# A change to a kernel

A Trainium2 kernel in Tile. Each change is traced through the code before it is run; then its result is given, and at the end why.

## The inputs

The reference program's inputs, by name, type and shape:

~~~text
L0_attn_hidden_states: float32 [2, 1024, 512]
L0_attn_Wq: float32 [512, 1024]
L0_attn_Wk: float32 [512, 1024]
L0_attn_Wv: float32 [512, 2048]
L0_attn_Wg: float32 [512, 2048]
L0_attn_Ws: float32 [512, 1024]
L0_attn_Wo: float32 [2048, 512]
L0_attn_g_norm_weight: float32 [128]
L0_ffn_w_router: float32 [2, 512]
L0_ffn_w_fc: float32 [2, 2048, 512]
L0_ffn_w_proj: float32 [2, 512, 2048]
~~~

## The kernel

This version passes the check below. Parts that the changes do not touch are left out, as marked.

~~~python
from contextlib import ExitStack
import concourse.bass as bass
import concourse.tile as tile
from concourse.ap import dram_disjoint_views
from concourse import mybir
from concourse.bass import ts
from concourse.masks import make_identity
from concourse._compat import with_exitstack
F32 = mybir.dt.float32
AF = mybir.ActivationFunctionType
ALU = mybir.AluOpType
AX = mybir.AxisListType
P = 128
B, T, D = 2, 1024, 512
NT = B * T // P
NBLK = B * T // 512
DC = D // P
NE, HID = 2, 2048
HQ = 512
NHQ = HID // HQ
H, DK, DV, M = 16, 64, 128, 64
HG = 4
NG = H // HG
NPR = HG // 2
NC = T // P
EPS = 1e-5
NSLOT = 17 * P
# ... lines 28 to 35 stand in the diff
    ctx: ExitStack,
    tc: tile.TileContext,
    x_in: bass.AP,
    w_fc: bass.AP,
    w_proj: bass.AP,
    w_router: bass.AP,
    w_q: bass.AP,
    w_ks: bass.AP,
    w_v: bass.AP,
    w_g: bass.AP,
    w_o: bass.AP,
    g_norm: bass.AP,
    out: bass.AP,
):
    nc = tc.nc
    PSUM = bass.MemoryType.PSUM
    const = ctx.enter_context(tc.tile_pool(name="const", bufs=1))
    large = ctx.enter_context(tc.tile_pool(name="large", bufs=14))
    wpool = ctx.enter_context(tc.tile_pool(name="wq", bufs=2))
    work = ctx.enter_context(tc.tile_pool(name="work", bufs=2))
    small = ctx.enter_context(tc.tile_pool(name="small", bufs=3))
    ps2 = ctx.enter_context(tc.tile_pool(name="ps2", bufs=2, space=PSUM))
    ps1 = ctx.enter_context(tc.tile_pool(name="ps1", bufs=1, space=PSUM))
    def token_rows(ph):
        return [large_tile([P, 4, ROW], f"x{ph}_{blk}") for blk in range(NBLK)]
    def large_tile(shape, name):
# ... lines 62 to 73 stand in the diff
    nc.gpsimd.memset(ones, 1.0)
    causal = const.tile([P, NPR, P], F32, tag="causal", name="causal")
    for h in range(NPR):
        nc.gpsimd.affine_select(
            out=causal[:, h, :],
            in_=ones,
            pattern=[[1, P]],
            compare_op=ALU.is_ge,
            fill=0.0,
            base=0,
            channel_multiplier=-1,
# ... lines 85 to 90 stand in the diff
    nc.vector.tensor_tensor(
        wd, wrow[:, :, :, 0].rearrange("p q c -> p c q"),
        wrow[:, :, :, 1].rearrange("p q c -> p c q"), ALU.subtract,
    )
    wd = wd.rearrange("p c q -> p (c q)")
    toki = const.tile([P, NT], mybir.dt.int32, tag="toki", name="toki")
    nc.gpsimd.iota(toki, pattern=[[P, NT]], base=0, channel_multiplier=1)
    tokid = const.tile([P, NT], F32, tag="tokid", name="tokid")
    nc.gpsimd.tensor_copy(tokid, toki)
    tili = const.tile([P, NT], mybir.dt.int32, tag="tili", name="tili")
# ... lines 101 to 113 stand in the diff
    gn = const.tile([P, 1], F32, tag="gn", name="gn")
    nc.sync.dma_start(out=gn, in_=g_norm)
    gnh = const.tile([P, 1], F32, tag="gnh", name="gnh")
    nc.vector.tensor_scalar(gnh, gn, 0.5, None, ALU.mult)
    sk_st, sv_st = [], []
    for b in range(B):
        sk = const.tile([P, NPR, 2 * M], F32, tag=f"sk{b}", name=f"sk{b}")
        sv = const.tile([P, NPR, 2 * DV], F32, tag=f"sv{b}", name=f"sv{b}")
        nc.gpsimd.memset(sk, 0.0)
# ... lines 123 to 128 stand in the diff
    x1_views = dram_disjoint_views(x1, NSLOT // P)
    out_views = dram_disjoint_views(out.rearrange("n p d -> (n p) d"), NSLOT // P)
    def load_w(src, name):
# ... lines 132 to 155 stand in the diff
        return small.tile(shape, dt, tag=tag, name=name, bufs=bufs)
    def load_expert(src, e, ck, name):
        t = large_tile([P, src.shape[2]], name)
        nc.sync.dma_start(
            out=t, in_=src[bass.ds(e * NHQ + ck, 1), :, :].rearrange("o p f -> p (o f)")
# ... lines 161 to 169 stand in the diff
            self.before = small_t([P, NT], "bef", f"bef{ph}")
            self.pos = small_t([P, NT], "pos", f"pos{ph}", mybir.dt.int32)
            self.own = small_t([P, NPASS], "own", f"own{ph}")
            self.seen = self.ranked = self.done = 0
        def feed(self):
            V, i = nc.vector, self.seen
            nm = f"{self.ph}_{i}"
            row = self.rows[i // 4][:, i % 4, :]
            st = small.tile([P, 6], F32, tag="bnst", name=f"bnst{nm}")
            V.bn_stats(st, row[:, 0:D])
            V.bn_aggr(row[:, D : D + 2], st)
            prod = work.tile([P, D], F32, tag="prod", name=f"pr{nm}", bufs=1)
            V.scalar_tensor_tensor(
                prod, row[:, 0:D], row[:, D : D + 1], wd, ALU.subtract, ALU.mult,
                accum_out=row[:, D + 2 : D + 3],
            )
            self.seen += 1
# ... lines 187 to 196 stand in the diff
            g = slice(i0, i0 + n)
            rows = self.rows[i0 // 4][:, i0 % 4 : i0 % 4 + n, :]
            nm = f"{ph}_{i0}"
            V.tensor_scalar(e1[:, g].unsqueeze(2), rows[:, :, D + 2 : D + 3], 0.0, None, ALU.is_lt)
            V.tensor_tensor_scan(
                run[:, g], ones[:, 0:n], e1[:, g],
                run[:, i0 - 1 : i0] if i0 else 0.0, ALU.mult, ALU.add,
            )
            V.tensor_tensor(before[:, g], run[:, g], e1[:, g], ALU.subtract)
# ... lines 206 to 213 stand in the diff
            V.tensor_tensor(self.pos[:, g], r0, r1, ALU.add)
            rstd = rows[:, :, D + 1 : D + 2]
            nc.scalar.activation(rstd, rstd, AF.Sqrt, bias=eps)
            V.reciprocal(rstd, rstd)
            for i in range(i0, i0 + n):
                nc.gpsimd.indirect_dma_start(
                    out=xs_views[i][:, :],
                    out_offset=bass.IndirectOffsetOnAxis(ap=self.pos[:, i : i + 1], axis=0),
                    in_=rows[:, i - i0, :],
# ... lines 223 to 246 stand in the diff
            nc.sync.dma_start(
                out=raw,
                in_=xs[bass.ds(self.first[ps], n * P), :].rearrange("(j p) f -> p j f", p=P),
            )
# ... lines 251 to 258 stand in the diff
            k = small_t([P, 1], "k", f"k{ph}")
# ... lines 260 to 270 stand in the diff
            V.tensor_scalar(f0, own[:, 0:1], float(self.passes[0] * P), None, ALU.mult)
            for j in range(1, NPASS):
                start = float(self.starts[j] * P + REGION)
                V.tensor_scalar(f1, f0, -1.0, start, ALU.mult, ALU.add)
                V.scalar_tensor_tensor(f[:, j : j + 1], f0, 2.0, own[:, j : j + 1], ALU.mult, ALU.mult)
                V.scalar_tensor_tensor(
                    f[:, j : j + 1], own[:, j : j + 1], -start, f[:, j : j + 1], ALU.mult, ALU.add
                )
                V.tensor_tensor(f[:, j : j + 1], f[:, j : j + 1], f1, ALU.add)
                if j < NPASS - 1:
                    V.scalar_tensor_tensor(
                        f0, own[:, j : j + 1], float(self.passes[j] * P), f0, ALU.mult, ALU.add
                    )
            V.tensor_scalar(tab[:, 2 : 2 + NPASS], own, -1.0, 1.0, ALU.mult, ALU.add)
            V.tensor_copy(tab[:, 3 + NPASS :], f[:, 1:])
            ld = nc.sync.value_load
            for e in range(NE):
                end = ld(tab[0:1, e : e + 1], min_val=e * REGION, max_val=e * REGION + NT * P)
                for t in range(1 + e):
                    nc.sync.dma_start(
                        out=xs_views[NT + e][bass.ds(end + t * P, P), :], in_=blank
                    )
            for j in range(1, NPASS):
                self.first.append(ld(
                    tab[0:1, 2 + NPASS + j : 3 + NPASS + j],
# ... lines 296 to 305 stand in the diff
            nc.vector.tensor_tensor(
                d.unsqueeze(2), raw[:, :, D + 1 : D + 2], raw[:, :, D + 2 : D + 3], ALU.mult
            )
            nc.vector.scalar_tensor_tensor(mw, d, -1.0, d, ALU.mult, ALU.min)
# ... lines 310 to 315 stand in the diff
                nc.vector.tensor_scalar(
                    xn, raw[:, j, 0:D], raw[:, j, D : D + 1], raw[:, j, D + 1 : D + 2],
                    ALU.subtract, ALU.mult,
                )
                tp = ps1.tile([P, DC, P], F32, tag="tr", name=f"lt{ph}_{ps}_{j}")
# ... lines 321 to 327 stand in the diff
            nc.scalar.activation(r, h, AF.Relu, scale=0.5)
            t = work.tile([P, n], F32, tag="sq", name=f"t{nm}")
            nc.vector.scalar_tensor_tensor(t, h, 0.5, r, ALU.mult, ALU.add)
            at = work.tile([P, n], F32, tag=A_TAGS[hc], name=f"a{nm}", bufs=3)
            nc.scalar.activation(at, t, AF.Square)
            return at
        def hidden(ps, ck, xT, wfc, a):
            n = PASSES[ps] * P
            for hc in range(HQ // P):
                nm = f"{ph}_{ps}_{ck}_{hc}"
                hp = ps2.tile([P, n], F32, tag="pj", name=f"hp{nm}")
                for dc in range(DC):
                    nc.tensor.matmul(
                        hp,
                        lhsT=wfc[:, dc * HQ + hc * P : dc * HQ + (hc + 1) * P],
                        rhs=xT[:, dc, :],
                        start=(dc == 0), stop=(dc == DC - 1),
                    )
                a.append(activate(hp, hc, nm))
                yield
        def token_sums(ps, xT):
            lo, hi = slice(0, 256), slice(256, 512)
            T = large_tile([P, 4, 2, 256], f"T{ph}_{ps}")
            V = nc.vector
            V.tensor_tensor(T[:, 0], xT[:, 0:2, hi], xT[:, 0:2, lo], ALU.subtract)
            V.tensor_tensor(T[:, 1], xT[:, 2:4, hi], T[:, 0], ALU.subtract)
            V.tensor_tensor(T[:, 2], xT[:, 2:4, hi], xT[:, 0:2, hi], ALU.subtract)
            V.tensor_tensor(T[:, 3], xT[:, 2:4, lo], T[:, 1], ALU.subtract)
            return T
        def weight_sums(ps, ck, wfc):
            w = wfc.rearrange("p (k d h) -> p k d h", k=2, d=2)
            lo, hi = slice(0, 256), slice(256, 512)
            S = large_tile([P, 4, 2, 256], f"S{ph}_{ps}_{ck}")
            G = nc.gpsimd
            G.tensor_tensor(S[:, 0], w[:, 0, :, hi], w[:, 1, :, hi], ALU.add)
            G.tensor_tensor(S[:, 1], S[:, 0], w[:, 0, :, lo], ALU.subtract)
            G.tensor_tensor(S[:, 2], w[:, 0, :, lo], w[:, 0, :, hi], ALU.subtract)
            G.tensor_tensor(S[:, 3], w[:, 1, :, lo], S[:, 1], ALU.subtract)
            return S
        def hidden_fast(ps, ck, xT, T, wfc, S, a):
            w = wfc.rearrange("p (k d h) -> p k d h", k=2, d=2)
            lo, hi = slice(0, 256), slice(256, 512)
            a += [None] * 4
            for q in range(2):
                nm = f"{ph}_{ps}_{ck}_{q}"
                first, second = ts(q, P), slice(256 + q * P, 256 + (q + 1) * P)
                U = ps2.tile([P, 256], F32, tag="pj", name=f"hU{nm}")
                V = ps2.tile([P, 256], F32, tag="pj", name=f"hV{nm}")
                C = ps1.tile([P, 256], F32, tag="st", name=f"hC{nm}")
                def product(bank, left, right, start):
                    for d in range(2):
                        nc.tensor.matmul(
                            bank, lhsT=left[:, d, :], rhs=right[:, d, :],
                            start=start and d == 0, stop=d == 1, skip_group_check=True,
                        )
                def keep(name):
                    t = work.tile([P, 256], F32, tag=name, name=f"{name}{nm}")
                    nc.scalar.copy(t, U)
                    return t
                hA = work.tile([P, 512], F32, tag="oT", name=f"hA{nm}")
                hB = work.tile([P, 512], F32, tag="oT", name=f"hB{nm}")
                product(U, w[:, 0, :, first], xT[:, 0:2, lo], True)
                p1 = keep("rC")
                product(V, S[:, 0, :, first], T[:, 0], True)
                product(C, w[:, 1, :, first], xT[:, 2:4, lo], True)
                nc.vector.tensor_tensor(hA[:, lo], C, p1, ALU.add)
                yield
                product(U, S[:, 1, :, first], T[:, 1], False)
                u2 = keep("e")
                yield
                product(U, S[:, 2, :, first], T[:, 2], False)
                u3 = keep("uT")
                nc.vector.tensor_tensor(hB[:, hi], V, u3, ALU.add)
                yield
                product(U, w[:, 1, :, second], T[:, 3], False)
                nc.scalar.copy(hB[:, lo], U)
                a[q + 2] = activate(hB, q + 2, nm + "b")
                yield
                product(V, S[:, 3, :, first], xT[:, 2:4, hi], False)
                nc.vector.tensor_tensor(hA[:, hi], V, u2, ALU.add)
                a[q] = activate(hA, q, nm + "a")
        def project(ps, ck, a, wp, ops, raw, mw):
            for j in range(PASSES[ps]):
                if ck == 0:
                    pool, tag = OP_TAGS[j]
                    ops.append(pool.tile([P, D], F32, tag=tag, name=f"op{ph}_{ps}_{j}"))
                for hc in range(HQ // P):
                    nc.tensor.matmul(
                        ops[j], lhsT=a[hc][:, ts(j, P)], rhs=wp[:, ts(hc, D)],
                        start=(ck == 0 and hc == 0), stop=(ck == NHQ - 1 and hc == HQ // P - 1),
                    )
                    yield
                if ck == NHQ - 1:
                    y = raw[:, j, 0:D]
                    nc.vector.scalar_tensor_tensor(
# ... lines 423 to 434 stand in the diff
        for ps in range(NPASS):
# ... lines 436 to 489 stand in the diff
                nc.tensor.matmul(
                    pj, lhsT=xT[u.blk][:, dc, ts(u.c % 4, P)], rhs=w[:, ts(dc, 512)],
                    start=(dc == 0), stop=(dc == DC - 1),
                )
            return pj
        def keys_slots(u):
            pj = project_tokens(u, u.wks, "pks")
            u.k = work.tile([P, HG * DK], F32, tag="k", name=f"k{u.nm}")
            nc.scalar.copy(u.k, pj[:, 0 : HG * DK])
            u.E = work.tile([P, HG * M], F32, tag="E", name=f"E{u.nm}", bufs=3)
            nc.vector.tensor_scalar(u.E, pj[:, HG * DK :], -32.0, 32.0, ALU.max, ALU.min)
            nc.scalar.activation(u.E, u.E, AF.Exp)
        def values(u):
            pj = project_tokens(u, u.wv, "pv")
            u.v = work.tile([P, HG * DV], F32, tag="v", name=f"v{u.nm}", bufs=3)
            nc.scalar.copy(u.v, pj)
        def gates(u):
            pj = project_tokens(u, u.wg, "pg")
            th = work.tile([P, HG * DV], F32, tag="th", name=f"th{u.nm}")
            nc.scalar.activation(th, pj, AF.Tanh, scale=0.5)
            u.sg = work.tile([P, HG * DV], F32, tag="sg", name=f"sg{u.nm}", bufs=3)
            nc.vector.scalar_tensor_tensor(u.sg, th, 1.0, pj, ALU.add, ALU.mult)
        def queries(u, prev):
            if u.c % 4:
                u.qT = prev.qT
                return
            u.qT = work.tile([P, NPR, 512], F32, tag="qT", name=f"qT{u.nm}")
            for pr in range(NPR):
                pj = ps2.tile([P, 512], F32, tag="pj", name=f"pq{u.nm}_{pr}")
                for dc in range(DC):
                    c0 = dc * HG * DK + pr * P
                    nc.tensor.matmul(
                        pj, lhsT=u.wq[:, c0 : c0 + P], rhs=xT[u.blk][:, dc, :],
                        start=(dc == 0), stop=(dc == DC - 1),
                    )
                nc.scalar.mul(u.qT[:, pr, :], pj, DK ** -0.5)
        def transpose_keys_slots(u):
            tp = ps1.tile([P, 2 * NPR, P], F32, tag="tr", name=f"tk{u.nm}")
# ... lines 528 to 532 left out
        def masked_products(u, name, lT, rT):
            m = work.tile([P, HG, P], F32, tag="msk", name=f"{name}{u.nm}", bufs=3)
            for j in range(2):
                r = slice(j * 64, (j + 1) * 64)
                pp = ps2.tile([P, NPR, P], F32, tag="at", name=f"{name}p{u.nm}_{j}")
# ... lines 538 to 558 left out
            op = ps1.tile([P, NPR, P], F32, tag="ok", name=f"ok{u.nm}")
# ... lines 560 to 573 left out
        def slot_softmax(u):
            tp = ps1.tile([P, HG, M], F32, tag="st", name=f"ts{u.nm}")
# ... lines 576 to 587 left out
        def update_key_state(u):
            if u.c == NC - 1:
                return
            sp = ps1.tile([P, NPR, 2 * M], F32, tag="st", name=f"skp{u.nm}")
# ... lines 592 to 596 left out
            for j in range(2):
                r, m = slice(j * DK, (j + 1) * DK), ts(j, M)
                st = sk_st[u.b][r, :, m]
# ... lines 600 to 603 left out
        def transpose_u(u):
            tp = ps1.tile([P, NPR, P], F32, tag="tr", name=f"tu{u.nm}")
# ... lines 606 to 609 left out
            u.uT = work.tile([P, NPR, P], F32, tag="uT", name=f"uT{u.nm}")
# ... lines 611 to 613 left out
        def outputs(u):
            op = ps1.tile([P, HG, DV], F32, tag="ov", name=f"ov{u.nm}")
            for pr in range(NPR):
# ... lines 617 to 622 left out
                for h in (2 * pr, 2 * pr + 1):
                    nc.tensor.matmul(
                        op[:, h, :], lhsT=u.Bm[:, h % 2 * NPR + pr, :], rhs=u.v[:, ts(h, DV)],
                        start=(u.c == 0), stop=(u.c == 0 or h % 2 == 1),
                    )
            sq = work.tile([P, HG, DV], F32, tag="sq", name=f"sq{u.nm}")
            nc.scalar.activation(sq, op, AF.Square)
            ms = small.tile([P, HG, 1], F32, tag="ms", name=f"ms{u.nm}")
            nc.vector.tensor_reduce(ms, sq, AX.X, ALU.add)
            nc.vector.tensor_tensor(ms, ms, u.rs, ALU.mult)
            nc.vector.tensor_tensor(ms, ms, u.rs, ALU.mult)
            nc.scalar.activation(ms, ms, AF.Sqrt, bias=eps, scale=1.0 / DV)
            nc.vector.reciprocal(ms, ms)
            nc.vector.tensor_tensor(ms, ms, u.rs, ALU.mult)
            sg = u.sg.rearrange("p (h v) -> p h v", h=HG)
            nc.gpsimd.tensor_tensor(sg, sg, ms.to_broadcast([P, HG, DV]), ALU.mult)
            u.og = work.tile([P, HG, DV], F32, tag="og", name=f"og{u.nm}")
            nc.vector.tensor_tensor(u.og, op, sg, ALU.mult)
        def update_value_state(u):
            if u.c == NC - 1:
                return
            sp = ps1.tile([P, NPR, DV], F32, tag="st", name=f"svp{u.nm}")
            for h in range(HG):
                j = h % 2
                nc.tensor.matmul(
                    sp[j * M : (j + 1) * M, h // 2, :],
                    lhsT=u.E[:, ts(h, M)], rhs=u.v[:, ts(h, DV)], start=True, stop=True,
                )
            for j in range(2):
                r, v = slice(j * M, (j + 1) * M), ts(j, DV)
                st = sv_st[u.b][r, :, v]
                if u.c == 0:
                    nc.vector.tensor_copy(st, sp[r, :, :])
                else:
                    nc.vector.tensor_tensor(st, sp[r, :, :], st, ALU.add)
        def transpose_out(u):
            tp = ps1.tile([P, HG, P], F32, tag="tr", name=f"to{u.nm}")
            for h in range(HG):
                nc.tensor.transpose(tp[:, h, :], u.og[:, h, :], ident)
# ... lines 662 to 668 stand in the diff
                    start=(h == 0), stop=(h == HG - 1),
                )
            x = rows[u.blk][:, u.c % 4, 0:D]
            nc.vector.tensor_tensor(x, pj, x, ALU.add)
# ... lines 673 to 680 stand in the diff
                    u.i = b * NC + c
                    u.blk = u.i // 4
# ... lines 683 to 728 stand in the diff
    from concourse.bass_utils import run_bass_kernel_spmd
    a = {k.removeprefix("L0_"): np.asarray(v) for k, v in inputs.items()}
    def columns(w, per):
        return w.reshape(DC, P, -1, per).transpose(2, 1, 0, 3)
    fc = a["ffn_w_fc"].reshape(NE, NHQ, HQ, DC, P).transpose(0, 1, 4, 3, 2)
    proj = a["ffn_w_proj"].reshape(NE, D, NHQ, HQ // P, P).transpose(0, 2, 4, 3, 1)
    ks = np.concatenate(
        [columns(a["attn_Wk"], HG * DK), columns(a["attn_Ws"], HG * M)], axis=3
    )
    laid = {
        "x": a["attn_hidden_states"].reshape(NT, P, D),
        "w_fc": fc.reshape(NE * NHQ, P, DC * HQ),
        "w_proj": proj.reshape(NE * NHQ, P, HQ // P * D),
        "w_router": a["ffn_w_router"].reshape(NE, DC, P).transpose(2, 1, 0).reshape(P, DC * NE),
        "w_q": columns(a["attn_Wq"], HG * DK).reshape(NG, P, -1),
        "w_ks": ks.reshape(NG, P, -1),
        "w_v": columns(a["attn_Wv"], HG * DV).reshape(NG, P, -1),
        "w_g": columns(a["attn_Wg"], HG * DV).reshape(NG, P, -1),
        "w_o": a["attn_Wo"].reshape(NG, HG, DV, D).transpose(0, 2, 1, 3).reshape(NG, P, -1),
        "g_norm": a["attn_g_norm_weight"].reshape(P, 1),
    }
    nc = bacc.Bacc("TRN2", target_bir_lowering=False, num_devices=1)
    arrays, args = {}, []
    for name, v in laid.items():
        v = np.ascontiguousarray(v)
        arrays[f"in_{name}_dram"] = v
        args.append(
            nc.dram_tensor(f"in_{name}_dram", v.shape, mybir.dt.from_np(v.dtype), kind="ExternalInput").ap()
        )
    args.append(nc.dram_tensor("out_0_dram", (NT, P, D), F32, kind="ExternalOutput").ap())
# ... lines 759 to 761 left out
    return r.results[0]["out_0_dram"].reshape(B, T, D)
~~~

## The check

Each version is built for the chip and then run in the instruction-level simulator with its race detector on. The run must end, and the outputs must be finite and agree with the reference within bounds. A version can fail by a data race, a semaphore race, a deadlock, NaN or inf, wrong values, a read of memory that it has not written, or a refusal by the build. The simulator fills memory that was never written with NaN and refuses most reads of bytes that still belong to an earlier tile. Tile gives a tile its slot at its first write; tiles of one tag take their slots in the order in which the code first writes them, while other ready work may be reordered; a deadlock over slots is found when the kernel is built.

## Change 1, to the kernel above

~~~diff
--- before.py
+++ after.py
@@ -28,8 +28,11 @@
 REGION = NSLOT + P
 ROW = D + 4
 NOTOK = 1 << 20
-FIRST = ((2, 4, 4, 4, 2, 1), (4, 4, 4, 2, 2), 1)
-LAST = ((4, 4, 4, 2, 2, 1), (4, 4, 4, 2, 1, 1), 2)
+def x1_block(blk):
+    return (blk + NBLK // 2) % NBLK
+NTB = T // P
+FIRST = ((2, 4, 2, 4, 1, 4), (4, 4, 4, 2, 2))
+LAST = ((4, 4, 4, 2, 2, 1), (4, 4, 4, 2, 1, 1))
 NPASS = 6
 @with_exitstack
 def tile_macaron(
@@ -62,12 +65,15 @@
         return large.tile(shape, F32, tag="big", name=name)
     rows = token_rows(0)
     wrow = wpool.tile([P, P, DC, NE], F32, tag="wq", name="wrow")
-    nc.scalar.dma_start(
-        out=wrow.rearrange("p q c e -> p (q c e)"),
-        in_=w_router.rearrange("q f -> (q f)").unsqueeze(0).to_broadcast([P, P * DC * NE]),
-    )
     for i in range(NT):
-        (nc.scalar if 0 < i < 4 else nc.sync).dma_start(out=rows[i // 4][:, i % 4, 0:D], in_=x_in[i])
+        (nc.scalar if i in (1, 3) else nc.sync).dma_start(
+            out=rows[i // 4][:, i % 4, 0:D], in_=x_in[i]
+        )
+        if i == 1:
+            nc.sync.dma_start(
+                out=wrow.rearrange("p q c e -> p (q c e)"),
+                in_=w_router.rearrange("q f -> (q f)").unsqueeze(0).to_broadcast([P, P * DC * NE]),
+            )
     ident = const.tile([P, P], F32, tag="ident", name="ident")
     make_identity(nc, ident)
     ones = const.tile([P, P], F32, tag="ones", name="ones")
@@ -85,6 +91,8 @@
         )
     eps = const.tile([P, 1], F32, tag="eps", name="eps")
     nc.gpsimd.memset(eps, EPS)
+    warm = const.tile([P, 1], F32, tag="warm", name="warm")
+    nc.scalar.activation(warm, eps, AF.Sqrt)
     strict = const.tile([P, P], F32, tag="strict", name="strict")
     nc.gpsimd.tensor_tensor(strict, causal[:, 0, :], ident, ALU.subtract)
     wd = const.tile([P, DC, P], F32, tag="wd", name="wd")
@@ -101,13 +109,13 @@
     nc.gpsimd.iota(tili, pattern=[[P, NT]], base=0, channel_multiplier=0)
     tile0 = const.tile([P, NT], F32, tag="tile0", name="tile0")
     nc.gpsimd.tensor_copy(tile0, tili)
-    def number_tokens(rows):
-        for blk in range(NBLK):
-            nc.gpsimd.tensor_copy(
-                rows[blk][:, :, ROW - 1 : ROW].bitcast(mybir.dt.int32),
-                toki[:, ts(blk, 4)].unsqueeze(2),
-            )
-    number_tokens(rows)
+    def number_tokens(rows, blk, to):
+        nc.gpsimd.tensor_copy(
+            rows[blk][:, :, ROW - 1 : ROW].bitcast(mybir.dt.int32),
+            toki[:, ts(to, 4)].unsqueeze(2),
+        )
+    for blk in range(NBLK):
+        number_tokens(rows, blk, x1_block(blk))
     blank = const.tile([P, ROW], F32, tag="blank", name="blank")
     nc.gpsimd.memset(blank[:, 0 : ROW - 1], 0.0)
     nc.gpsimd.memset(blank[:, ROW - 1 : ROW].bitcast(mybir.dt.int32), NOTOK)
@@ -123,6 +131,10 @@
         nc.gpsimd.memset(sv, 0.0)
         sk_st.append(sk)
         sv_st.append(sv)
+    sloti = work.tile([P, 2 * P], mybir.dt.int32, tag="e", name="sloti")
+    nc.gpsimd.iota(sloti, pattern=[[1, 2 * P]], base=0, channel_multiplier=0)
+    slot = work.tile([P, 2 * P], F32, tag="uT", name="slot")
+    nc.gpsimd.tensor_copy(slot, sloti)
     xs = tc.dram_tile([NE * REGION, ROW], F32, name="xs")
     xs_views = dram_disjoint_views(xs, NT + NE)
     x1 = tc.dram_tile([NT * P, D], F32, name="x1")
@@ -132,24 +144,26 @@
         t = large_tile([P, src.shape[1]], name)
         nc.sync.dma_start(out=t, in_=src)
         return t
-    def layernorm_T(x, blk, ph):
-        xT = large_tile([P, DC, 512], f"xnT{ph}_{blk}")
-        for j in range(4):
-            nm = f"{ph}_{blk}_{j}"
-            st = small.tile([P, 6], F32, tag="bnst", name=f"bnst{nm}")
-            nc.vector.bn_stats(st, x[:, j, 0:D])
-            mv = small.tile([P, 2], F32, tag="mv", name=f"mv{nm}")
-            nc.vector.bn_aggr(mv, st)
-            rstd = small.tile([P, 1], F32, tag="rstd", name=f"rstd{nm}")
-            nc.scalar.activation(rstd, mv[:, 1:2], AF.Sqrt, bias=eps)
-            nc.vector.reciprocal(rstd, rstd)
-            xn = work.tile([P, D], F32, tag="og", name=f"xn{nm}")
-            nc.vector.tensor_scalar(xn, x[:, j, 0:D], mv[:, 0:1], rstd, ALU.subtract, ALU.mult)
-            tp = ps1.tile([P, DC, P], F32, tag="tr", name=f"lt{nm}")
-            for dc in range(DC):
-                nc.tensor.transpose(tp[:, dc, :], xn[:, ts(dc, P)], ident)
-            nc.scalar.copy(xT[:, :, ts(j, P)], tp)
-        return xT
+    def layernorm_T(src, xT, b, ph):
+        for blk in range(2 * b, 2 * b + 2):
+            xT[blk] = large_tile([P, DC, 512], f"xnT{ph}_{blk}")
+            for j in range(4):
+                nm = f"{ph}_{blk}_{j}"
+                x = work.tile([P, D], F32, tag="xr", name=f"xr{nm}")
+                nc.sync.dma_start(out=x, in_=src[ts(x1_block(blk) * 4 + j, P), :])
+                st = small.tile([P, 6], F32, tag="bnst", name=f"bnst{nm}")
+                nc.vector.bn_stats(st, x)
+                mv = small.tile([P, 2], F32, tag="mv", name=f"mv{nm}")
+                nc.vector.bn_aggr(mv, st)
+                rstd = small.tile([P, 1], F32, tag="rstd", name=f"rstd{nm}")
+                nc.scalar.activation(rstd, mv[:, 1:2], AF.Sqrt, bias=eps)
+                nc.vector.reciprocal(rstd, rstd)
+                nc.vector.tensor_scalar(x, x, mv[:, 0:1], rstd, ALU.subtract, ALU.mult)
+                tp = ps1.tile([P, DC, P], F32, tag="tr", name=f"ln{nm}")
+                for dc in range(DC):
+                    nc.tensor.transpose(tp[:, dc, :], x[:, ts(dc, P)], ident)
+                nc.scalar.copy(xT[blk][:, :, ts(j, P)], tp)
+                yield
     A_TAGS = ("kET", "v", "sg", "msk")
     OP_TAGS = ((ps2, "at"), (ps2, "at"), (ps1, "ok"), (ps1, "ov"))
     def small_t(shape, tag, name, dt=F32, bufs=2):
@@ -161,9 +175,9 @@
         )
         return t
     class Mixture:
-        def __init__(self, ph, plan):
-            self.ph, self.rows = ph, None
-            self.passes, self.groups, self.lead = plan
+        def __init__(self, ph, plan, split):
+            self.ph, self.rows, self.split = ph, None, split
+            self.passes, self.groups = plan
             self.starts = [sum(self.passes[:j]) for j in range(NPASS)]
             self.e1 = small_t([P, NT], "e1", f"e1{ph}")
             self.run = small_t([P, NT], "run", f"run{ph}")
@@ -187,10 +201,6 @@
             if self.seen == self.ranked + self.groups[self.done]:
                 self.rank(self.groups[self.done])
                 self.done += 1
-                if self.done == self.lead:
-                    self.lead_pass()
-                elif self.done == len(self.groups):
-                    self.rest()
         def rank(self, n):
             V, ph, e1, run, before = nc.vector, self.ph, self.e1, self.run, self.before
             i0 = self.ranked
@@ -206,8 +216,8 @@
             rp = ps1.tile([P, NT], F32, tag="st", name=f"rp{nm}")
             nc.tensor.matmul(rp[:, 0:n], lhsT=strict, rhs=e1[:, g], start=True, stop=False)
             nc.tensor.matmul(rp[:, 0:n], lhsT=ones, rhs=before[:, g], start=False, stop=True)
-            r0 = small_t([P, n], "r0", f"r0{nm}")
-            r1 = small_t([P, n], "r1", f"r1{nm}")
+            r0 = self.r0 = small_t([P, n], "r0", f"r0{nm}")
+            r1 = self.r1 = small_t([P, n], "r1", f"r1{nm}")
             V.tensor_tensor(r0, tokid[:, g], rp[:, 0:n], ALU.subtract)
             V.scalar_tensor_tensor(r1, rp[:, 0:n], float(REGION), r0, ALU.add, ALU.subtract)
             V.tensor_tensor(r1, r1, e1[:, g], ALU.mult)
@@ -223,24 +233,58 @@
                     in_offset=None,
                 )
             self.ranked += n
-        def count(self, name):
-            total = ps1.tile([P, 1], F32, tag="ok", name=f"{name}p{self.ph}")
-            n = self.ranked
-            nc.tensor.matmul(total, lhsT=ones, rhs=self.run[:, n - 1 : n], start=True, stop=True)
+        def count(self, name, *ns):
+            total = ps1.tile([P, len(ns)], F32, tag="ok", name=f"{name}p{self.ph}")
+            for i, n in enumerate(ns):
+                nc.tensor.matmul(
+                    total[:, i : i + 1], lhsT=ones, rhs=self.run[:, n - 1 : n],
+                    start=True, stop=True,
+                )
             return total
         def lead_pass(self):
             V, ph, own = nc.vector, self.ph, self.own
             half = self.passes[0] * P
-            total = self.count("nl")
+            total = self.count("nl", self.ranked)
             tab = small_t([P, 2], "ltab", f"ltab{ph}", mybir.dt.int32)
+            self.base = small_t([P, 1], "base", f"base{ph}")
+            V.tensor_scalar(tab[:, 0:1], total, float(half), None, ALU.is_ge)
+            V.tensor_scalar(self.base, total, float(half), float(REGION), ALU.is_ge, ALU.mult)
+            V.tensor_copy(tab[:, 1:2], self.base)
             V.tensor_scalar(own[:, 0:1], total, float(half), None, ALU.is_lt)
-            V.tensor_scalar(tab[:, 0:1], total, float(half), None, ALU.is_ge)
-            V.tensor_scalar(tab[:, 1:2], total, float(half), float(REGION), ALU.is_ge, ALU.mult)
             ld = nc.sync.value_load
             self.ex = [ld(tab[0:1, 0:1], min_val=0, max_val=1)]
             self.first = [ld(tab[0:1, 1:2], min_val=0, max_val=REGION)]
             self.wfc0 = load_expert(w_fc, self.ex[0], 0, f"wfc{ph}_0_0")
+            self.wp0 = load_expert(w_proj, self.ex[0], 0, f"wp{ph}_0_0")
             self.raw0 = self.load_tokens(0)
+        def pick(self):
+            V, n, s = nc.vector, self.ranked, self.passes[0] * P
+            rel = small_t([P, n], "rel", "rel")
+            V.scalar_tensor_tensor(rel, self.r0, self.base, self.r1, ALU.subtract, ALU.add)
+            one = work.tile([P, n, s], F32, tag="qT", name="one")
+            for i in range(n):
+                last = V.tensor_scalar(one[:, i, :], slot, rel[:, i : i + 1], None, ALU.is_equal)
+            xT = large_tile([P, DC, s], "xsT_0")
+            for half in range(2):
+                pp = ps2.tile([P, 2, s], F32, tag="at", name=f"pick{half}")
+                for dc in range(2):
+                    for i in range(n):
+                        nc.tensor.matmul(
+                            pp[:, dc, :], lhsT=self.xn[i][:, ts(2 * half + dc, P)],
+                            rhs=one[:, i, :], start=(i == 0), stop=(i == n - 1),
+                        )
+                nc.scalar.copy(xT[:, 2 * half : 2 * half + 2, :], pp)
+            return xT, last
+        def normalize(self):
+            self.xn = []
+            for i in range(self.ranked):
+                row = self.rows[0][:, i, :]
+                xn = work.tile([P, D], F32, tag=("og", "sq")[i // 2], name=f"xn0_{i}")
+                nc.vector.tensor_scalar(
+                    xn, row[:, 0:D], row[:, D : D + 1], row[:, D + 1 : D + 2],
+                    ALU.subtract, ALU.mult,
+                )
+                self.xn.append(xn)
         def load_tokens(self, ps):
             n = self.passes[ps]
             raw = large_tile([P, n, ROW], f"xs{self.ph}_{ps}")
@@ -251,8 +295,9 @@
             return raw
         def rest(self):
             V, ph, own = nc.vector, self.ph, self.own
-            n1 = small_t([P, 1], "n1", f"n1s{ph}")
-            V.tensor_copy(n1, self.count("n1"))
+            n1 = small_t([P, 2], "n1", f"n1s{ph}")
+            V.tensor_copy(n1, self.count("n1", NTB, NT))
+            n0, n1 = n1[:, 0:1], n1[:, 1:2]
             tab = small_t([P, 2 + 2 * NPASS], "tab", f"tab{ph}", mybir.dt.int32)
             V.tensor_scalar(tab[:, 0:1], n1, -1.0, float(NT * P), ALU.mult, ALU.add)
             V.tensor_scalar(tab[:, 1:2], n1, float(REGION), None, ALU.add)
@@ -260,11 +305,24 @@
             lt = small_t([P, NT], "lt", f"lt{ph}")
             V.tensor_scalar(lt, tile0, n1, float(NT * P), ALU.add, ALU.is_lt)
             V.tensor_reduce(k, lt, AX.X, ALU.add)
-            for j, cap in enumerate(self.passes):
-                if j:
-                    V.tensor_scalar(own[:, j : j + 1], k, float(cap), None, ALU.is_ge)
-                if j < NPASS - 1:
-                    V.scalar_tensor_tensor(k, own[:, j : j + 1], -float(cap), k, ALU.mult, ALU.add)
+            fixed = [0]
+            if self.split:
+                j = NPASS - 1
+                fixed.append(j)
+                V.tensor_tensor(own[:, j : j + 1], n1, n0, ALU.subtract)
+                V.tensor_scalar(
+                    own[:, j : j + 1], own[:, j : j + 1], float(self.passes[j] * P), None, ALU.is_le
+                )
+            for j in fixed:
+                V.scalar_tensor_tensor(
+                    k, own[:, j : j + 1], -float(self.passes[j]), k, ALU.mult, ALU.add
+                )
+            free = sorted(set(range(NPASS)) - set(fixed), key=lambda j: (-self.passes[j], j))
+            for j in free:
+                cap = float(self.passes[j])
+                V.tensor_scalar(own[:, j : j + 1], k, cap, None, ALU.is_ge)
+                if j != free[-1]:
+                    V.scalar_tensor_tensor(k, own[:, j : j + 1], -cap, k, ALU.mult, ALU.add)
             f0 = small_t([P, 1], "f0", f"f0{ph}")
             f1 = small_t([P, 1], "f1", f"f1{ph}")
             f = small_t([P, NPASS], "f", f"f{ph}")
@@ -296,10 +354,10 @@
                     min_val=0, max_val=NE * REGION - self.passes[j] * P,
                 ))
                 self.ex.append(ld(tab[0:1, 2 + j : 3 + j], min_val=0, max_val=1))
-    def ffn(m, views, feed_rest):
+    def ffn(m, views):
         ph, PASSES = m.ph, m.passes
         first, ex = m.first, m.ex
-        def transpose_tokens(ps, raw):
+        def weigh_tokens(ps, raw):
             n = PASSES[ps]
             mw = small_t([P, n], "mw", f"mw{ph}_{ps}")
             d = small_t([P, n], "d", f"d{ph}_{ps}")
@@ -310,6 +368,9 @@
             nc.scalar.activation(mw, mw, AF.Exp)
             nc.vector.tensor_scalar(mw, mw, 2.0, 2.0, ALU.mult, ALU.add)
             nc.vector.reciprocal(mw, mw)
+            return mw
+        def transpose_tokens(ps, raw):
+            n = PASSES[ps]
             xT = large_tile([P, DC, n * P], f"xsT{ph}_{ps}")
             for j in range(n):
                 xn = work.tile([P, D], F32, tag="og", name=f"xn{ph}_{ps}_{j}")
@@ -321,7 +382,7 @@
                 for dc in range(DC):
                     nc.tensor.transpose(tp[:, dc, :], xn[:, ts(dc, P)], ident)
                 nc.scalar.copy(xT[:, :, ts(j, P)], tp)
-            return xT, mw
+            return xT
         def activate(h, hc, nm):
             n = h.shape[-1]
             r = work.tile([P, n], F32, tag="th", name=f"r{nm}")
@@ -423,12 +484,15 @@
                         y, ops[j], mw[:, j : j + 1], y, ALU.mult, ALU.add
                     )
                     tok = raw[:, j, ROW - 1 : ROW].bitcast(mybir.dt.int32)
+                    to, most = views[m.starts[ps] + j], NT * P - 1
+                    if m.split and ps == NPASS - 1:
+                        to, most = to[0:T, :], T - 1
                     nc.gpsimd.indirect_dma_start(
-                        out=views[m.starts[ps] + j],
+                        out=to,
                         out_offset=bass.IndirectOffsetOnAxis(ap=tok, axis=0),
                         in_=y,
                         in_offset=None,
-                        bounds_check=NT * P - 1,
+                        bounds_check=most,
                         oob_is_err=False,
                     )
         pending = None
@@ -436,54 +500,74 @@
             ops = []
             for ck in range(NHQ):
                 if ps == 0 and ck == 0:
-                    wfc, raw = m.wfc0, m.raw0
-                    xT, mw = transpose_tokens(0, raw)
-                    while feed_rest and m.seen < NT:
-                        m.feed()
+                    wfc, wp, raw = m.wfc0, m.wp0, m.raw0
+                    if m.split:
+                        m.normalize()
+                        xT, last = m.pick()
+                    else:
+                        xT = transpose_tokens(0, raw)
                 else:
                     wfc = load_expert(w_fc, ex[ps], ck, f"wfc{ph}_{ps}_{ck}")
-                wp = load_expert(w_proj, ex[ps], ck, f"wp{ph}_{ps}_{ck}")
-                if ck == 1 and ps + 1 < NPASS:
+                    wp = load_expert(w_proj, ex[ps], ck, f"wp{ph}_{ps}_{ck}")
+                if ck == (0 if ps else 2) and ps + 1 < NPASS:
                     raw_next = m.load_tokens(ps + 1)
                 a = []
                 if PASSES[ps] == 4:
                     if ck == 0:
-                        T = token_sums(ps, xT)
-                    steps = hidden_fast(ps, ck, xT, T, wfc, weight_sums(ps, ck, wfc), a)
+                        Ts = token_sums(ps, xT)
+                    steps = hidden_fast(ps, ck, xT, Ts, wfc, weight_sums(ps, ck, wfc), a)
                 else:
                     steps = hidden(ps, ck, xT, wfc, a)
+                yield ps, ck
                 for _ in steps:
                     for _ in range(2 if PASSES[ps] == 4 and pending else 0):
                         next(pending, None)
+                    yield ps, ck
+                if ps == 0 and ck == 0:
+                    mw = weigh_tokens(0, raw)
+                    if m.split:
+                        with tc.issue_after(last.ins):
+                            while m.seen < NT:
+                                m.feed()
+                if ps == 0 and ck == 1:
+                    m.rest()
                 if ck == NHQ - 1 and ps + 1 < NPASS:
-                    xT_next, mw_next = transpose_tokens(ps + 1, raw_next)
+                    mw_next = weigh_tokens(ps + 1, raw_next)
+                    xT_next = transpose_tokens(ps + 1, raw_next)
                 for _ in pending or ():
                     pass
                 pending = project(ps, ck, a, wp, ops, raw, mw)
-            raw, xT, mw = raw_next, xT_next, mw_next
+            if ps + 1 < NPASS:
+                raw, xT, mw = raw_next, xT_next, mw_next
         for _ in pending:
             pass
     class Unit:
         pass
-    def attention(ph, then):
-        rows = then.rows = token_rows(ph)
-        xT = []
-        for blk in range(NBLK):
+    class Attention:
+        def __init__(self, ph):
+            self.ph, self.rows, self.xT, self.weights = ph, [None] * NBLK, [None] * NBLK, {}
+        def norm(self, b):
+            return layernorm_T(x1, self.xT, b, self.ph)
+        def load_rows(self, blk):
+            self.rows[blk] = large_tile([P, 4, ROW], f"x{self.ph}_{blk}")
             for j in range(4):
-                dma = nc.scalar if blk == 0 else nc.sync
-                dma.dma_start(out=rows[blk][:, j, 0:D], in_=x1[ts(blk * 4 + j, P), :])
-            xT.append(layernorm_T(rows[blk], blk, ph))
-        number_tokens(rows)
-        weights = {}
-        def group_weights(g):
-            if g not in weights:
-                wq = wpool.tile([P, DC * HG * DK], F32, tag="wq", name=f"wq{g}")
+                nc.sync.dma_start(
+                    out=self.rows[blk][:, j, 0:D], in_=x1[ts(x1_block(blk) * 4 + j, P), :]
+                )
+            number_tokens(self.rows, blk, blk)
+        def group_weights(self, b, g):
+            if (b, g) not in self.weights:
+                wq = wpool.tile([P, DC * HG * DK], F32, tag="wq", name=f"wq{b}_{g}")
+                wks = load_w(w_ks[g], f"wks{b}_{g}")
                 nc.sync.dma_start(out=wq, in_=w_q[g])
-                weights[g] = (
-                    load_w(w_ks[g], f"wks{g}"), wq, load_w(w_v[g], f"wv{g}"),
-                    load_w(w_g[g], f"wg{g}"), load_w(w_o[g], f"wo{g}"),
-                )
-            return weights[g]
+                self.weights[b, g] = (
+                    wks, wq, load_w(w_v[g], f"wv{b}_{g}"),
+                    load_w(w_g[g], f"wg{b}_{g}"), load_w(w_o[g], f"wo{b}_{g}"),
+                )
+            return self.weights[b, g]
+    def attention(att, then, then_steps):
+        rows, xT = att.rows, att.xT
+        then.rows = rows
         def project_tokens(u, w, name):
             pj = ps2.tile([P, 512], F32, tag="pj", name=f"{name}{u.nm}")
             for dc in range(DC):
@@ -662,7 +746,8 @@
             u.oT = work.tile([P, HG, P], F32, tag="oT", name=f"oT{u.nm}")
             nc.scalar.activation(u.oT, tp, AF.Copy, scale=gnh)
         def project_out(u):
-            pj = ps2.tile([P, D], F32, tag="pj", name=f"po{u.nm}")
+            tag = "at" if u.i >= NT - 2 and u.g == NG - 1 else "pj"
+            pj = ps2.tile([P, D], F32, tag=tag, name=f"po{u.nm}")
             for h in range(HG):
                 nc.tensor.matmul(
                     pj, lhsT=u.oT[:, h, :], rhs=u.wo[:, ts(h, D)],
@@ -673,8 +758,8 @@
             if u.g == NG - 1:
                 then.feed()
         units = []
-        for g in range(NG):
-            for b in range(B):
+        for b in range(B):
+            for g in range(NG):
                 for c in range(NC):
                     u = Unit()
                     u.g, u.b, u.c = g, b, c
@@ -683,46 +768,73 @@
                     u.nm = f"_{g}_{u.i}"
                     units.append(u)
         n = len(units)
+        norm = att.norm(1)
         for i in range(n + 2):
             cur = units[i] if i < n else None
             mid = units[i - 1] if 1 <= i <= n else None
             old = units[i - 2] if i >= 2 else None
+            def step():
+                if not cur:
+                    next(then_steps)
             if mid:
                 slot_scores(mid)
             if cur:
-                cur.wks, cur.wq, cur.wv, cur.wg, cur.wo = group_weights(cur.g)
+                cur.wks, cur.wq, cur.wv, cur.wg, cur.wo = att.group_weights(cur.b, cur.g)
                 keys_slots(cur)
+            step()
             if mid:
                 slot_softmax(mid)
             if old:
                 transpose_out(old)
             if cur:
                 values(cur)
+            step()
             if mid:
                 transpose_u(mid)
             if old:
                 project_out(old)
+            step()
             if mid:
                 update_key_state(mid)
                 slot_weights(mid)
             if cur:
                 gates(cur)
+            step()
             if mid:
                 outputs(mid)
                 update_value_state(mid)
+            step()
             if cur:
                 transpose_keys_slots(cur)
                 running_sum(cur, mid)
                 queries(cur, mid)
                 scores(cur)
-    first_mixture = Mixture(0, FIRST)
-    last_mixture = Mixture(2, LAST)
+                if cur.g == NG - 1 and cur.b == 0:
+                    next(norm)
+                if cur.g == 0 and cur.c in (1, 2):
+                    att.load_rows(2 * cur.b + cur.c - 1)
+                if cur.g == NG - 1 and cur.b == B - 1:
+                    if cur.c == 2:
+                        then.lead_pass()
+                    elif cur.c == 4:
+                        next(then_steps)
+    first_mixture = Mixture(0, FIRST, True)
+    last_mixture = Mixture(2, LAST, False)
+    att = Attention(1)
     first_mixture.rows = rows
     for i in range(FIRST[1][0]):
         first_mixture.feed()
-    ffn(first_mixture, x1_views, True)
-    attention(1, last_mixture)
-    ffn(last_mixture, out_views, False)
+    first_mixture.lead_pass()
+    norm = att.norm(0)
+    for ps, ck in ffn(first_mixture, x1_views):
+        if ps == NPASS - 1 and ck >= 2:
+            next(norm, None)
+    for _ in norm:
+        pass
+    last_steps = ffn(last_mixture, out_views)
+    attention(att, last_mixture, last_steps)
+    for _ in last_steps:
+        pass
 def kernel(**inputs):
     import numpy as np
     import concourse.bacc as bacc
~~~

### Trace

1. The diff in order.
 - Constants: `x1_block`, `NTB = 8`; FIRST passes become (2,4,2,4,1,4), LAST keeps (4,4,4,2,2,1); `lead` goes.
 - Input loads: `wrow` moves to `sync` after tile 1.
 - `warm` [P,1]; `number_tokens` per block, with `to`.
 - `sloti` (tag "e"), `slot` (tag "uT").
 - `layernorm_T` becomes a generator reading x1 through tag "xr".
 - Mixture: `split`; `lead_pass` and `rest` are called from outside; `r0`/`r1` kept; `count` takes several columns in ps1 tag "ok"; `base`, `wp0`, `pick` (PSUM "at", work "qT"), `normalize` ("og", "sq").
 - `rest`: new ownership with `fixed` and `free`.
 - `ffn` becomes a generator; `rest()` at ps 0, ck 1; `load_tokens(ps+1)` at ck 2 of pass 0, else ck 0; bound T-1 on the last split pass.
 - Attention: batch-major units, rows and weights per batch, `step()` in the tail, `project_out` tag "at" for the last two units.

2. Token numbers. `rows[blk]` of the first mixture gets `toki` of block (blk+2)%4, so batch 0 lands in x1 rows 1024..2047 and batch 1 in 0..1023. The readers use `x1[ts(x1_block(blk) * 4 + j, P), :]`: block 0 reads tile rows 8..11. They match.

3. Can the split pass hold a batch 0 token, which `most = T - 1` would drop? `own` 1 means expert 0. `own[5]` is 1 when expert 1 has at most 512 tokens in batch 1, so expert 0 has at least 512 there. With k = ceil(N0/128), the last expert 0 pass starts at slot (k-4)*128 and holds at most its last 512 tokens, all of batch 1. Otherwise expert 1 owns it, starting at (13-k)*128 and holding 384+128k-N0, at most 511, out of more than 512 in batch 1. No batch 0 token reaches it.

4. Can the greedy choice miss k? Free caps in FIRST are 4,4,2,1, covering every number 0..11. With own0=1, own5=0, N0 is at most 1535, so k is at most 12 and 10 remain; with both owned, at most 16-6=10. The minimum also fits: own0=1 means over 256 tokens, k at least 3. Covered.

5. `pick`. `rel = (r0 - base) + r1` is pos minus base. For the chosen expert it is the rank; for the other it is negative or at least REGION less 2048, beyond 255. The lead expert has at least 256 of 512 tokens, so all 256 columns are filled. `pp` is 2*256*4 = 2048 bytes, one bank; the dc=1 `start` clears bits only after dc=0's sums are complete, and the Trainium skill's PSUM page says the clear leaves data alone. `self.r0` is the group 0 tile, as feeds resume only after `pick`. Four `xn` tiles use two slots each of "og" and "sq". Operands are SBUF for the vector compare and lhsT/rhs, PSUM for output. Legal.

6. Early norm reads. norm(0) starts at ps 5, ck 2. Pass 4's `project` at ck 3 is drained in ps 5, ck 0, so its scatters precede those reads. Pass 5 writes `to[0:T, :]` only, disjoint from rows 1024 and up.

7. Big slots (14) in attention. Batch 0, g=3: xT 2, rows 2, weights 4, norm(1) xT 2, next weights 4: 14. `load_rows(2)` comes at b=1, c=1, when xT[0] and xT[1] have no later reader. At c=4 of the last group: xT[3], rows 2, weights 4, wfc0, wp0, raw0, xsT, T, S: 13. It fits.

8. Tail tags. hA and hB use "oT" with two slots, as does `u.oT`. At i=n the third segment, which writes hB, follows `project_out(old)`. At i=n+1, `hB[:, hi]` stands before `project_out(old)`, with hA and oT holding both slots. Is that a cycle? `project_out` writes an "at" bank, not the "pj" banks U and V hold, and needs nothing from hB; the scheduler may run it first. No cycle there.

9. `rest()` in the last mixture. It runs under `if ps == 0 and ck == 1:`, after `for _ in steps`. Its first product is `total = ps1.tile([P, len(ns)], F32, tag="ok", ...)`, and ps1 has `bufs=1`. Who else holds "ok"? `OP_TAGS[2] = (ps1, "ok")`, taken by `project` when PASSES[0] exceeds 2. In FIRST, PASSES[0]=2: only the "at" banks, so "ok" is free. In LAST, PASSES[0]=4.

10. Run LAST by hand. Ck 0: no pending; `pending = project(0, 0, ...)`. Ck 1: `hidden_fast` yields 8 times (4 per q), each followed by two `next(pending)`, 16 matmuls. The ninth, in step 5, is j=2, hc=0: first write of ops[2] in "ok". Then `rest()` asks for "ok" again. ops[2] accumulates with `stop=(ck == NHQ - 1 ...)` and is read only at ck 3, so its slot is free only after `project(0, 3)`.

11. Can `project(0, 3)` run before `rest()`, as in step 8? It needs `wp` of ck 3, a "big" tile. At ck 2 the code emits wfc, wp, then `raw_next = m.load_tokens(1)`, whose DMA is addressed by `self.first[1]`. That register comes from `tab`, from `f`, from `own` and k, from n1, from `count("n1", NTB, NT)`. So raw_next's first write waits for the count. S of ck 2 and wfc, wp, S of ck 3 share its tag and are first written after it. Thus: count waits for "ok"; "ok" waits for `project(0, 3)`; that waits for wp of ck 3; that waits behind raw_next; raw_next waits for the count. The cycle closes.

12. Did the old code avoid it? There `rest()` ran inside `feed`: before pass 0's `project` in the first mixture, and in attention for the last, before any ops tile. The move makes the hold overlap. Feeding is no obstacle: all 16 tiles are ranked by i=n+1, since groups 4+4+4+2+1+1 = 16.

13. Weighing. The token order, split bound, one-hot selection, big slots and tail tags hold up. The "ok" bank cycle does not depend on timing, data or reordering, and would be met at build, before any simulated access. The forecast is a deadlock over slots in the last mixture's pass 0.

Verdict before the run: it deadlocks (chance of passing: 7 in 100).

### Result

The version deadlocked.

~~~text
DeadlockException: Deadlock detected!
Tile n1p2_11736 (needed by I-11737, InstMatmult from kernel.py::239) is waiting for a slot of tag 'ok' of pool 'ps1' (bufs=1); all of that tag's slots are held by op2_0_2_11698.
If the tiles on a line above must be live at the same time, raise bufs= for their tag or give some of them another tag.
  line 871, in kernel: with tile.TileContext(nc) as tc:
~~~

## Trying a fix

Steps 9 to 11 found this fault. `n1p2_11736` is the count tile of `rest()` in mixture 2, requested by the matmul I-11737. `op2_0_2_11698`, which holds the only 'ok' slot, is `ops[2]` of pass 0. The count needs a bank that holds no output sum.

~~~diff
--- before.py
+++ after.py
@@ -235,5 +235,5 @@
             self.ranked += n
         def count(self, name, *ns):
-            total = ps1.tile([P, len(ns)], F32, tag="ok", name=f"{name}p{self.ph}")
+            total = ps1.tile([P, len(ns)], F32, tag="st", name=f"{name}p{self.ph}")
             for i, n in enumerate(ns):
                 nc.tensor.matmul(
~~~

The count now follows `hC` of ck 1 in "st". That tile frees at `hA[:, lo]`, which needs no later weights, and `V.tensor_copy(n1, ...)` frees the count before the next `hC`. No PSUM bank is added. In attention, `nl` joins only short "st" uses, and its inputs are ranked eight tiles earlier. The main risk is a race or another slot cycle that the build had not reached. Chance of passing: 77 in 100.

The patched version passed the check.

The pass confirms that moving the count to "st" breaks the cycle and that `nl` can share that tag; nothing ran on a chip. It cures the fault for the check and keeps the change; the counts now take turns with the other "st" tiles, which are `hC` and `rp` in the mixtures and `ts`, `skp` and `svp` in attention. That the uses of `ts` and `skp` are short rests on left-out lines. The forecast's "ranked eight tiles earlier" is false: the eight tiles of batch 0 are ranked by unit c=1, g=0 of batch 1, 25 units before the last `lead_pass`.

## Why change 1 failed

Tiles of one tag share the `bufs` slots that their pool gives the tag, as the message shows for 'ok'. A second tile of a one-slot tag may therefore be requested while the first is live only if the first can finish without it. Before the change, `rest()` ran inside `feed`, before any ops tile of its mixture existed, so no accumulator of that mixture held the tag.

On a chip. The build stops while the instructions are being ordered, so no program exists and nothing reaches a chip.

The trace in hindsight. Steps 9 to 11 decided it. The message names the two tiles; the rest of the cycle follows from the code. Step 12 holds on why the earlier order was safe. Step 8 leaned on the scheduler being free to run `project_out` before the `hB` write. The patched version keeps the token numbering, ownership, `pick`, "big" slots and tail tags of steps 2 to 8 and passes, so none of them fails the check on the tested inputs.

To carry over. When a call that takes a tile is moved, list which live tiles hold its tag at the new place, for every pass plan. Where they hold all the slots, check whether the last use of the tile whose slot it needs depends, even through tile order or a loaded address, on the moved call's result.
